# A change to a kernel

A Trainium2 kernel in raw Bass. Each change is traced through the code before it is run; then its result is given, and at the end why.

## The inputs

From the reference program:

~~~python
kernel_name = 'mk_conv_preact_d1_conv_nchw384_946706'
_drawn_inputs = setup_inputs
def setup_inputs(seed: int = 0):
    np.random.seed(seed)
    _w = jnp.asarray
    def _rec_inputs():
        import jax
        import jax.numpy as jnp
        _gk = jax.random.key(seed)
        x = -4.65e-05 + 0.9999 * jax.random.normal(jax.random.fold_in(_gk, 1), (32, 384, 64, 64), jnp.float32)
        return x
    x = _rec_inputs()
    def _L0_conv_setup():
        import jax, jax.numpy as jnp
        from jax import lax
        import numpy as np
        H, W = (64, 64)
        K = 5
        SIGMA = 0.5
        CHAN_PER_POS = 8
        INIT_STRIDE = 16
        BATCH = 32
        def _num_offsets(h, w, s):
            ny = (h - s) // s * 2 + 1
            nx = (w - s) // s * 2 + 1
            return (ny, nx, ny * nx - 1)
        def _displace(x, off_int):
            _, _, _, h, w = x.shape
            def shift_one(xp, dxy):
                dx, dy = (dxy[0], dxy[1])
                ys = jnp.arange(h) - dy
                xs = jnp.arange(w) - dx
                ym = (ys >= 0) & (ys < h)
                xm = (xs >= 0) & (xs < w)
                ysc = jnp.clip(ys, 0, h - 1)
                xsc = jnp.clip(xs, 0, w - 1)
                out = xp[:, :, ysc][:, :, :, xsc]
                return out * (ym[:, None] & xm[None, :]).astype(xp.dtype)
            return jax.vmap(shift_one, in_axes=(1, 0), out_axes=1)(x, off_int)
        key = jax.random.key(seed)
        k1, k2 = jax.random.split(key)
        ny, nx, npos = _num_offsets(H, W, INIT_STRIDE)
        C = npos * CHAN_PER_POS
        x = jax.random.normal(k1, (BATCH, C, H, W), dtype=jnp.float32)
        offs = []
        for ih in range(-(ny // 2), ny // 2 + 1):
            for iw in range(-(nx // 2), nx // 2 + 1):
                if ih == 0 and iw == 0:
                    continue
                offs.append([iw * INIT_STRIDE, ih * INIT_STRIDE])
        offset = jnp.asarray(np.array(offs, dtype=np.float32))
        offset = offset + jax.random.uniform(k2, offset.shape, dtype=jnp.float32, minval=-0.4, maxval=0.4)
        return {'x': x, 'offset': offset}
    _L0_conv_all = _L0_conv_setup()
    _L0_conv_in = {k: v for k, v in _L0_conv_all.items() if k in ('offset', )}
    del _L0_conv_all
    return {
        "x": x,
        "L0_conv_offset": _L0_conv_in["offset"],
    }
def setup_inputs(seed=0):
    import zlib
    import numpy as np
    out = dict(_drawn_inputs(seed))
    spreads = {}
    factors = {}
    for name, (base, spread) in spreads.items():
        noise = np.random.default_rng([zlib.crc32(name.encode()), seed]).standard_normal(out[name].shape)
        drawn = base * np.exp(spread * noise) if base else spread * noise
        out[name] = jnp.asarray(drawn.astype(out[name].dtype))
    for name, factor in factors.items():
        out[name] = (out[name] * factor).astype(out[name].dtype)
    return out
~~~

## The kernel

This version passes the check below.

~~~python
import concourse.bass as bass
from concourse import mybir
from contextlib import ExitStack
F32 = mybir.dt.float32
I32 = mybir.dt.int32
ALU = mybir.AluOpType
ACT = mybir.ActivationFunctionType
AX = mybir.AxisListType
BATCH, CH, HW = 32, 384, 64
P = 128
POSITIONS = 48
B = 2
LANES = 4
R = 4
BLOCKS = HW // R
SUPER = 24
NSUPER = CH // SUPER
Q = SUPER // LANES
POS = 3
QP = Q // POS
GROUPS = 2
QG = Q // GROUPS
ROW = R * HW
STEP = Q * ROW
HALF = QG * ROW
CHUNK = 2 * ROW
CHUNKS = QG
STEPS = BATCH // B
TOTAL = NSUPER * STEPS
SLOTS = 16
PAIR = 2
LEAD = 2
AHEAD = PAIR * (LEAD + 1)
RING = 4
BEHIND = 2
KINDS = R + 1
TAPS = 5
EPS = 1e-5
ROUND = 12582912.0
FAR = 200.0
OUT = 1024.0
def displaced_conv(nc: bass.Bass, x: bass.AP, offset: bass.AP, out: bass.AP):
    def tiled(a):
        return a.rearrange("(m b) (s q a) (h r) w -> m b s (a h) q (r w)", b=B, s=NSUPER, q=Q, a=LANES, r=R)
    x_t, out_t = tiled(x), tiled(out)
    off_row = offset.rearrange("(o p) k -> o (p k)", o=1)
    with ExitStack() as ctx:
        def sb(name, shape, dt=F32):
            return ctx.enter_context(nc.sbuf_tensor(name, shape, dt))
        def sem(name):
            return ctx.enter_context(nc.semaphore(name))
        xin = sb("xin", [P, SLOTS, Q, ROW])
        norm = sb("norm", [P, 2, R, Q * HW])
        y = sb("y", [P, 2, POS, R, LANES, 32])
        stats = sb("stats", [P, RING, PAIR, CHUNKS, 3 * GROUPS])
        summands = sb("summands", [P, PAIR, CHUNKS, 3 * GROUPS])
        both = sb("both", [P, 2, PAIR * GROUPS, 3])
        mean_sq = sb("mean_sq", [P, 2, PAIR * GROUPS])
        minus_mean = sb("minus_mean", [P, 2, PAIR * GROUPS])
        inner = sb("inner", [P, 2, PAIR * GROUPS])
        spread = sb("spread", [P, 2, PAIR * GROUPS])
        var = sb("var", [P, 2, PAIR * GROUPS])
        rstd = sb("rstd", [P, 2, PAIR * GROUPS])
        bias = sb("bias", [P, 2, PAIR * GROUPS])
        mhalf = sb("mhalf", [P, PAIR * GROUPS])
        ones = sb("ones", [P, P])
        next_ay = sb("next_ay", [P, POS, R, P])
        ay = sb("ay", [P, POS, R, P])
        ax = sb("ax", [P, POS, HW])
        lane_i = sb("lane_i", [P, 1], I32)
        lane = sb("lane", [P, 1])
        half_lane = sb("half_lane", [P, 1])
        low_a = sb("low_a", [P, 1])
        low = sb("low", [P, 1])
        image = sb("image", [P, 1])
        same = sb("same", [P, B])
        back = sb("back", [P, 1])
        column_i = sb("column_i", [P, P // B, B], I32)
        column = sb("column", [P, P // B, B])
        grid_i = sb("grid_i", [P, KINDS, HW], I32)
        grid = sb("grid", [P, KINDS, HW])
        src_i = sb("src_i", [P, KINDS], I32)
        src = sb("src", [P, KINDS])
        off = sb("off", [P, POSITIONS, 2])
        offc = sb("offc", [P, POSITIONS, 2])
        rnd_a = sb("rnd_a", [P, POSITIONS, 2])
        rnd = sb("rnd", [P, POSITIONS, 2])
        sub = sb("sub", [P, POSITIONS, 2])
        tap = sb("tap", [P, TAPS, POSITIONS * 2])
        tap_sq = sb("tap_sq", [P, TAPS, POSITIONS * 2])
        tap_e = sb("tap_e", [P, TAPS, POSITIONS * 2])
        tap_sum = sb("tap_sum", [P, POSITIONS, 2])
        tap_inv = sb("tap_inv", [P, POSITIONS, 2])
        shift5 = sb("shift5", [P, POSITIONS, KINDS])
        sub5 = sb("sub5", [P, POSITIONS, KINDS])
        gain = sb("gain", [P, POSITIONS])
        place5 = sb("place5", [P, POSITIONS, KINDS])
        ok_lo = sb("ok_lo", [P, POSITIONS, KINDS])
        ok_hi = sb("ok_hi", [P, POSITIONS, KINDS])
        valid5 = sb("valid5", [P, POSITIONS, KINDS])
        far5 = sb("far5", [P, POSITIONS, KINDS])
        place = sb("place", [P, POSITIONS, KINDS])
        t_int = sb("t_int", [P, POS, KINDS, HW])
        t_full = sb("t_full", [P, POS, KINDS, HW])
        t_isq = sb("t_isq", [P, POS, KINDS, HW])
        t_fsq = sb("t_fsq", [P, POS, KINDS, HW])
        t_exp = sb("t_exp", [P, POS, KINDS, HW])
        t_msk = sb("t_msk", [P, POS, KINDS, HW])
        next_ax = sb("next_ax", [P, POS, HW])
        yp = ctx.enter_context(nc.psum_tensor("yp", [P, LANES, 512], F32))
        xp = ctx.enter_context(nc.psum_tensor("xp", [P, 4, 2, ROW], F32))
        loaded = [sem(f"loaded{i}") for i in range(SLOTS)]
        stored = [sem(f"stored{i}") for i in range(SLOTS)]
        off_loaded = sem("off_loaded")
        bn_done = sem("bn_done")
        summands_free = sem("summands_free")
        copied = sem("copied")
        first_summands = sem("first_summands")
        summands_ready = sem("summands_ready")
        stat_summed = sem("stat_summed")
        first_sums = sem("first_sums")
        sums_ready = sem("sums_ready")
        small = sem("small")
        coef_ready = sem("coef_ready")
        norm0_ready = sem("norm0_ready")
        norm1_ready = sem("norm1_ready")
        norm1_free = sem("norm1_free")
        y_done = sem("y_done")
        y_ready = sem("y_ready")
        x_started = sem("x_started")
        x_done = sem("x_done")
        result0_ready = sem("result0_ready")
        result1_ready = sem("result1_ready")
        consts = sem("consts")
        filled = sem("filled")
        shifts = sem("shifts")
        prep = sem("prep")
        taps_sq = sem("taps_sq")
        taps_exp = sem("taps_exp")
        dist_ready = sem("dist_ready")
        sq_ready = sem("sq_ready")
        exp_ready = sem("exp_ready")
        made = sem("made")
        next_ax_ready = sem("next_ax_ready")
        next_ay_ready = sem("next_ay_ready")
        mats_ready = [sem(f"mats{k}_ready") for k in range(POS)]
        ax_ready = sem("ax_ready")
        block = ctx.enter_context(nc.Block())
        SMALLS = 6
        ADDS = 2
        PAIRS = TOTAL // PAIR
        SPARE = 2
        IOTAS = 2 * LANES + 1 + LANES + 2 * 2
        FILLS = 2
        def run(step):
            def superblock(c, head=False, tail=False):
                for s in range(STEPS):
                    step(c, s, head, tail)
            superblock(0, head=True)
            with nc_engine[0].Fori(1, NSUPER - 1) as c:
                superblock(c)
            superblock(NSUPER - 1, tail=True)
        nc_engine = [None]
        @block.sync
        def _(sync):
            sync.dma_start(off[:, :, :], off_row.to_broadcast([P, 2 * POSITIONS])).then_inc(off_loaded, 16)
            def load(c, s):
                for b in range(B):
                    sync.dma_start(xin[b:P:B, s], x_t[s, b, c]).then_inc(loaded[s], 16)
            for s in range(SLOTS):
                load(0, s)
            with sync.Fori(1, NSUPER) as c:
                for s in range(SLOTS):
                    sync.wait_ge(stored[s], 16 * B * c)
                    load(c, s)
            for s in range(SLOTS):
                sync.wait_ge(stored[s], 16 * B * NSUPER)
        @block.gpsimd
        def _(pool):
            nc_engine[0] = pool
            for a in range(LANES):
                rows = slice(32 * a, 32 * a + 32)
                pool.iota(grid_i[rows, 0:R, :], pattern=[[1, R], [-1, R], [-R, BLOCKS]], base=0,
                          channel_multiplier=R // B).then_inc(consts, 1)
                pool.iota(src_i[rows, 0:R], pattern=[[1, R]], base=0, channel_multiplier=R // B).then_inc(consts, 1)
                pool.iota(lane_i[rows], pattern=[[0, 1]], base=0, channel_multiplier=1).then_inc(consts, 1)
            pool.wait_ge(consts, 3 * LANES)
            pool.iota(column_i[:], pattern=[[0, P // B], [1, B]], base=0, channel_multiplier=0).then_inc(consts, 1)
            pool.wait_ge(consts, 3 * LANES + 1)
            for q in range(QP):
                rows = slice(64 * q, 64 * q + 64)
                pool.iota(grid_i[rows, R:KINDS, :], pattern=[[0, 1], [-1, HW]], base=0,
                          channel_multiplier=1).then_inc(consts, 1)
                pool.iota(src_i[rows, R:KINDS], pattern=[[0, 1]], base=0, channel_multiplier=1).then_inc(consts, 1)
            pool.wait_ge(consts, IOTAS)
            pool.memset(mhalf[:, :], -0.5).then_inc(filled, 1)
            def whole_distances(c):
                if c is 0:
                    pool.wait_ge(shifts, 1)
                else:
                    pool.wait_ge(made, c)
                pool.tensor_tensor(t_int[:], grid[:, None, :, :].to_broadcast([P, POS, KINDS, HW]),
                                   place[:, bass.ds(POS * c, POS), :].unsqueeze(3).to_broadcast([P, POS, KINDS, HW]),
                                   ALU.add).then_inc(dist_ready, 1)
            def full_distances(c):
                pool.wait_ge(dist_ready, 2 * c + 1)
                pool.tensor_tensor(t_full[:], t_int[:],
                                   sub5[:, bass.ds(POS * c, POS), :].unsqueeze(3).to_broadcast([P, POS, KINDS, HW]),
                                   ALU.add).then_inc(dist_ready, 1)
            def column_matrices(c):
                pool.wait_ge(made, c + 1)
                if c is not 0:
                    pool.wait_ge(ax_ready, STEPS * c)
                pool.tensor_tensor(next_ax[:], t_msk[:, :, R, :],
                                   gain[:, bass.ds(POS * c, POS)].unsqueeze(2).to_broadcast([P, POS, HW]),
                                   ALU.mult).then_inc(next_ax_ready, 1)
            def make_summands(pair, j, early=False):
                pool.wait_ge(bn_done, PAIR * CHUNKS * (pair + 1))
                if pair is not 0:
                    pool.wait_ge(stat_summed, pair)
                pool.sem_inc(summands_free, 1)
                source = stats[:, j].rearrange("p t n (g f) -> p (t n g) f", f=3)
                target = summands[:].rearrange("p t n (g f) -> p (t n g) f", f=3)
                pool.tensor_scalar(target[:, :, 1:3], source[:, :, 1:3], 1.0, 0.0, ALU.mult, ALU.add).then_inc(copied, 1)
                pool.wait_ge(copied, pair + 1)
                ready = pool.tensor_tensor(target[:, :, 0:1], source[:, :, 1:2], source[:, :, 1:2], ALU.mult)
                if early:
                    ready.then_inc(first_summands, 1)
                else:
                    ready.then_inc(summands_ready, PAIR)
            def coefficients(pair, v, early=False, used=True):
                mean = both[:, v, :, 1]
                if early:
                    pool.wait_ge(first_sums, pair + 1)
                else:
                    pool.wait_ge(sums_ready, PAIR * (pair - 1))
                if used:
                    pool.wait_ge(norm0_ready, PAIR * (pair - 1))
                    pool.wait_ge(norm1_ready, PAIR * (pair - 1))
                pool.tensor_tensor(mean_sq[:, v], mean, mean, ALU.mult).then_inc(small, 1)
                pool.tensor_scalar(minus_mean[:, v], mean, -1.0, 0.0, ALU.mult, ALU.add).then_inc(small, 1)
                pool.tensor_scalar(inner[:, v], both[:, v, :, 2], 2.0 / CHUNK, EPS, ALU.mult,
                                   ALU.add).then_inc(small, 1)
                pool.wait_ge(small, SMALLS * pair + 3)
                pool.tensor_tensor(spread[:, v], inner[:, v], both[:, v, :, 0], ALU.add).then_inc(small, 1)
                pool.wait_ge(small, SMALLS * pair + 4)
                pool.tensor_tensor(var[:, v], spread[:, v], mean_sq[:, v], ALU.subtract).then_inc(small, 1)
                pool.wait_ge(small, SMALLS * pair + 5)
                pool.tensor_tensor(rstd[:, v], var[:, v], mhalf[:, :], ALU.pow).then_inc(small, 1)
                pool.wait_ge(small, SMALLS * pair + 6)
                pool.tensor_tensor(bias[:, v], minus_mean[:, v], rstd[:, v], ALU.mult).then_inc(coef_ready, 1)
            def normalise(t, s, pair, first=False):
                pool.wait_ge(coef_ready, pair + 1)
                if not first:
                    pool.wait_ge(y_done, t - 1)
                pool.sem_inc(norm1_free, 1)
                cv, col = s // PAIR % 2, GROUPS * (s % PAIR) + 1
                cols = slice(QG * HW, 2 * QG * HW)
                pool.tensor_scalar(norm[:, s % 2, :, cols].rearrange("p r (q w) -> p q r w", w=HW),
                                   xin[:, s, QG:].rearrange("p q (r w) -> p q r w", w=HW),
                                   rstd[:, cv, col:col + 1], bias[:, cv, col:col + 1],
                                   ALU.mult, ALU.add).then_inc(norm1_ready, 1)
            whole_distances(0)
            full_distances(0)
            make_summands(0, 0, early=True)
            coefficients(0, 0, early=True, used=False)
            normalise(0, 0, 0, first=True)
            column_matrices(0)
            make_summands(1, 1, early=True)
            def step(c, s, head, tail):
                t, p = STEPS * c + s, STEPS // PAIR * c + s // PAIR
                if not (tail and s == STEPS - 1):
                    normalise(t + 1, (s + 1) % STEPS, STEPS // PAIR * c + (s + 1) // PAIR, first=head and s == 0)
                if head and s == 0:
                    coefficients(1, 1, early=True, used=False)
                if not (tail and s // PAIR + LEAD >= STEPS // PAIR):
                    if s % PAIR == 0:
                        make_summands(p + LEAD, (s // PAIR + LEAD) % RING)
                    else:
                        coefficients(p + LEAD, (s // PAIR + LEAD) % 2)
                if not tail:
                    if s == 2:
                        whole_distances(c + 1)
                    if s == 4:
                        full_distances(c + 1)
                    if s == 10:
                        column_matrices(c + 1)
            run(step)
        @block.vector
        def _(dve):
            nc_engine[0] = dve
            n = [0]
            def own(ins):
                n[0] += 1
                ins.then_inc(prep, 1)
            def settle():
                dve.wait_ge(prep, n[0])
            def tsc(o, i, s1, s2, op0, op1):
                own(nc.vector.tensor_scalar(o, i, s1, s2, op0, op1))
            def shift_and_fraction():
                dve.wait_ge(consts, IOTAS)
                own(nc.vector.tensor_copy(lane[:], lane_i[:]))
                own(nc.vector.tensor_copy(column[:], column_i[:]))
                own(nc.vector.tensor_copy(grid[:], grid_i[:]))
                own(nc.vector.tensor_copy(src[:], src_i[:]))
                settle()
                tsc(half_lane[:], lane[:], 0.5, -0.25, ALU.mult, ALU.add)
                settle()
                tsc(low_a[:], half_lane[:], ROUND, 0.0, ALU.add, ALU.add)
                settle()
                tsc(low[:], low_a[:], -ROUND, 0.0, ALU.add, ALU.add)
                settle()
                own(nc.vector.scalar_tensor_tensor(out=image[:], in0=low[:], scalar=-2.0, in1=lane[:],
                                                   op0=ALU.mult, op1=ALU.add))
                settle()
                own(nc.vector.tensor_copy(same[:, 1:2], image[:]))
                tsc(same[:, 0:1], image[:], -1.0, 1.0, ALU.mult, ALU.add)
                tsc(back[:], image[:], -float(R // B), 0.0, ALU.mult, ALU.add)
                settle()
                nc.vector.tensor_scalar(ones[:].rearrange("p (n b) -> p n b", b=B), column[:], image[:, 0:1],
                                        1.0 / (CHUNKS * P // B), ALU.is_equal, ALU.mult).then_inc(filled, 1)
                tsc(grid[:, 0:R], grid[:, 0:R], back[:, 0:1], 0.0, ALU.add, ALU.add)
                tsc(src[:, 0:R], src[:, 0:R], back[:, 0:1], 0.0, ALU.add, ALU.add)
                dve.wait_ge(off_loaded, 16)
                tsc(offc[:], off[:], FAR, -FAR, ALU.min, ALU.max)
                settle()
                tsc(rnd_a[:], offc[:], ROUND, 0.0, ALU.add, ALU.add)
                settle()
                tsc(rnd[:], rnd_a[:], -ROUND, 0.0, ALU.add, ALU.add)
                settle()
                own(nc.vector.tensor_tensor(sub[:], offc[:], rnd[:], ALU.subtract))
                for kind in range(KINDS):
                    own(nc.vector.tensor_copy(shift5[:, :, kind], rnd[:, :, 1 if kind < R else 0]))
                settle()
                for kind in range(KINDS):
                    own(nc.vector.tensor_copy(sub5[:, :, kind], sub[:, :, 1 if kind < R else 0]))
                for k in range(TAPS):
                    tsc(tap[:, k, :], sub[:].rearrange("p n k -> p (n k)"), float(k - TAPS // 2), 0.0, ALU.add, ALU.add)
                own(nc.vector.tensor_tensor(place5[:], shift5[:],
                                            src[:, None, :].to_broadcast([P, POSITIONS, KINDS]), ALU.add))
                settle()
                nc.vector.engine_nop().then_inc(taps_sq, 1)
                tsc(ok_lo[:], place5[:], 0.0, 0.0, ALU.is_ge, ALU.add)
                tsc(ok_hi[:], place5[:], float(HW - 1), 0.0, ALU.is_le, ALU.add)
                settle()
                own(nc.vector.tensor_tensor(valid5[:], ok_lo[:], ok_hi[:], ALU.mult))
                settle()
                tsc(far5[:], valid5[:], -OUT, OUT, ALU.mult, ALU.add)
                settle()
                own(nc.vector.tensor_tensor(place[:], shift5[:], far5[:], ALU.add))
                settle()
                nc.vector.engine_nop().then_inc(shifts, 1)
            def gain_sums():
                dve.wait_ge(taps_exp, 1)
                own(nc.vector.tensor_reduce(tap_sum[:].rearrange("p n k -> p (n k)"),
                                            tap_e[:].rearrange("p t m -> p m t"), AX.X, ALU.add))
            def all_gains():
                settle()
                own(nc.vector.reciprocal(tap_inv[:], tap_sum[:]))
                settle()
                own(nc.vector.tensor_tensor(gain[:], tap_inv[:, :, 0], tap_inv[:, :, 1], ALU.mult))
                settle()
            def values(c):
                dve.wait_ge(exp_ready, c + 1)
                if c is not 0:
                    dve.wait_ge(next_ax_ready, c)
                    dve.wait_ge(next_ay_ready, B * c)
                nc.vector.scalar_tensor_tensor(out=t_msk[:].rearrange("p a k w -> p (a k w)"),
                                               in0=t_isq[:].rearrange("p a k w -> p (a k w)"), scalar=4.0,
                                               in1=t_exp[:].rearrange("p a k w -> p (a k w)"),
                                               op0=ALU.is_le, op1=ALU.mult).then_inc(made, 1)
            def swap_rows(c):
                if c is not 0:
                    dve.wait_ge(y_done, STEPS * c)
                dve.wait_ge(next_ay_ready, B * (c + 1))
                for k in range(POS):
                    nc.vector.tensor_copy(ay[:, k], next_ay[:, k]).then_inc(mats_ready[k], STEPS)
            def swap_columns(c):
                dve.wait_ge(next_ax_ready, c + 1)
                if c is not 0:
                    dve.wait_ge(x_done, ADDS * STEPS * c)
                nc.vector.tensor_copy(ax[:], next_ax[:]).then_inc(ax_ready, STEPS)
            def statistics(c, s, n, pair=None):
                if n == 0:
                    dve.wait_ge(loaded[s], 16 * B * (c + 1))
                if pair is not None:
                    if isinstance(pair, int) and pair < RING + LEAD:
                        dve.wait_ge(first_summands, pair - RING + 1)
                    else:
                        dve.wait_ge(summands_ready, PAIR * (pair - RING + 1 - LEAD))
                nc.vector.bn_stats(stats[:, s // PAIR % RING, s % PAIR, n, :],
                                   xin[:, s].rearrange("p (g q) f -> p q f g", g=GROUPS)[:, n]).then_inc(bn_done, 1)
            def sums(pair, v, early=False, read=False):
                if read:
                    dve.wait_ge(coef_ready, pair - 1)
                dve.wait_ge(stat_summed, pair + 1)
                ready = nc.vector.tensor_reduce(
                    both[:, v].rearrange("p (t g) f -> p t (g f)", t=PAIR),
                    xp[:, 3, 1, 0:PAIR * GROUPS * 9].rearrange("p (t n e) -> p t e n", t=PAIR, n=CHUNKS), AX.X, ALU.add)
                if early:
                    ready.then_inc(first_sums, 1)
                else:
                    ready.then_inc(sums_ready, PAIR)
            def add_x(t, s, part):
                dve.wait_ge(x_done, ADDS * t + part + 1)
                if part == 0:
                    at = xin[:, s, 4:6, :]
                    nc.vector.tensor_tensor(at, xp[:, 2:4, 0], at, ALU.add).then_inc(result0_ready, 1)
                else:
                    at = xin[:, s, 0:4, :].rearrange("p (k h) f -> p h k f", h=QP)
                    nc.vector.tensor_tensor(at, xp[:, 0:2], at, ALU.add).then_inc(result1_ready, 1)
            def all_statistics(s):
                for part in range(CHUNKS):
                    statistics(0, s, part)
            shift_and_fraction()
            nc.vector.engine_nop().then_inc(result0_ready, SPARE)
            nc.vector.engine_nop().then_inc(result1_ready, SPARE)
            all_statistics(0)
            all_statistics(1)
            gain_sums()
            sums(0, 0, early=True)
            all_gains()
            values(0)
            all_statistics(2)
            swap_columns(0)
            swap_rows(0)
            all_statistics(3)
            sums(1, 1, early=True)
            all_statistics(4)
            all_statistics(5)
            def step(c, s, head, tail):
                t, p = STEPS * c + s, STEPS // PAIR * c + s // PAIR
                start = head and s == 0
                far = (s + AHEAD) % STEPS
                c_far = c + (s + AHEAD) // STEPS
                more = not (tail and s + AHEAD >= STEPS)
                s_old = (s - 1) % SLOTS
                ring_used = far % PAIR == 0 and not (head and s + AHEAD < PAIR * RING)
                if more:
                    statistics(c_far, far, 0, p + LEAD + 1 if ring_used else None)
                    statistics(c_far, far, 1)
                if s == STEPS - 1 and not tail:
                    swap_rows(c + 1)
                if not start:
                    add_x(t - 1, s_old, 0)
                if more:
                    statistics(c_far, far, 2)
                if not start:
                    add_x(t - 1, s_old, 1)
                if s == 0 and not head:
                    swap_columns(c)
                if s % PAIR == 0 and not (tail and s // PAIR + LEAD >= STEPS // PAIR):
                    sums(p + LEAD, (s // PAIR + LEAD) % 2, read=True)
                if not tail and s == 9:
                    values(c + 1)
            run(step)
            for part in range(ADDS):
                add_x(TOTAL - 1, STEPS - 1, part)
        @block.scalar
        def _(act):
            nc_engine[0] = act
            act.wait_ge(taps_sq, 1)
            nc.scalar.activation(tap_sq[:], tap[:], ACT.Square).then_inc(taps_sq, 1)
            act.wait_ge(taps_sq, 2)
            nc.scalar.activation(tap_e[:], tap_sq[:], ACT.Exp, scale=-2.0).then_inc(taps_exp, 1)
            def square(c, part):
                source, target = ((t_int, t_isq), (t_full, t_fsq))[part]
                act.wait_ge(dist_ready, 2 * c + part + 1)
                nc.scalar.activation(target[:], source[:], ACT.Square).then_inc(sq_ready, 1)
            def exponential(c):
                act.wait_ge(sq_ready, 2 * c + 2)
                nc.scalar.activation(t_exp[:], t_fsq[:], ACT.Exp, scale=-2.0).then_inc(exp_ready, 1)
            def fill_rows(c, part):
                if part == 0:
                    act.wait_ge(made, c + 1)
                    if c is not 0:
                        act.wait_ge(mats_ready[POS - 1], STEPS * c)
                nc.scalar.activation(next_ay[:].rearrange("p n r (m b) -> p n (r m) b", b=B)[:, :, :, part],
                                     t_msk[:, :, 0:R].rearrange("p n r m -> p n (r m)"), ACT.Identity,
                                     scale=same[:, part:part + 1]).then_inc(next_ay_ready, 1)
            def normalise(t, s, pair, first):
                act.wait_ge(coef_ready, pair + 1)
                if not first:
                    act.wait_ge(y_done, t - 1)
                cv, col = s // PAIR % 2, GROUPS * (s % PAIR)
                cols = slice(0, QG * HW)
                nc.scalar.activation(norm[:, s % 2, :, cols].rearrange("p r (q w) -> p q r w", w=HW),
                                     xin[:, s, 0:QG].rearrange("p q (r w) -> p q r w", w=HW),
                                     ACT.Identity, bias=bias[:, cv, col:col + 1],
                                     scale=rstd[:, cv, col:col + 1]).then_inc(norm0_ready, 1)
            def copy_y(t, v, first):
                act.wait_ge(y_done, t + 1)
                if not first:
                    act.wait_ge(x_done, ADDS * (t - 1))
                nc.scalar.activation(y[:, v].rearrange("p k r a m -> p a (k r) m"),
                                     yp[:, :, 0:POS * P].rearrange("p a (n m) -> p a n m", m=32),
                                     ACT.Copy).then_inc(y_ready, 1)
            square(0, 0)
            square(0, 1)
            exponential(0)
            act.wait_ge(filled, FILLS)
            for part in range(B):
                fill_rows(0, part)
            normalise(0, 0, 0, True)
            def store(c, s, t):
                act.wait_ge(result0_ready, SPARE + t + 1)
                act.wait_ge(result1_ready, SPARE + t + 1)
                for b in range(B):
                    act.dma_start(out_t[s, b, c], xin[b:P:B, s]).then_inc(stored[s], 16)
            def step(c, s, head, tail):
                t = STEPS * c + s
                if not (tail and s == STEPS - 1):
                    normalise(t + 1, (s + 1) % STEPS, STEPS // PAIR * c + (s + 1) // PAIR, head and s == 0)
                copy_y(t, s % 2, head and s <= 1)
                if s >= BEHIND:
                    store(c, s - BEHIND, t - BEHIND)
                elif not head:
                    store(c - 1, s - BEHIND + STEPS, t - BEHIND)
                if not tail:
                    if s == 4:
                        square(c + 1, 0)
                    if s == 6:
                        square(c + 1, 1)
                    if s == 7:
                        exponential(c + 1)
                    if 10 <= s < 10 + B:
                        fill_rows(c + 1, s - 10)
            run(step)
            for s in range(STEPS - BEHIND, STEPS):
                store(NSUPER - 1, s, TOTAL - STEPS + s)
        @block.tensor
        def _(pe):
            def sum_stats():
                nc.tensor.matmul(xp[:, 3, 1, 0:PAIR * GROUPS * 9], ones[:, :],
                                 summands[:].rearrange("p t n s -> p (t n s)"),
                                 start=True, stop=True).then_inc(stat_summed, 1)
            def y_product(k, v):
                for r in range(R):
                    for a in range(LANES):
                        rows = slice(32 * a, 32 * a + 32)
                        last = nc.tensor.matmul(yp[:, a, P * k:P * (k + 1)], norm[rows, v, r, P * k:P * (k + 1)],
                                                ay[rows, k, r, :], start=(r == 0), stop=(r == R - 1))
                if k == POS - 1:
                    last.then_inc(y_done, 1)
            def x_product(k, v):
                for r in range(R):
                    for h, m in ((0, 0), (1, 0), (0, 1), (1, 1)):
                        rows, outs = slice(64 * h, 64 * h + 64), slice(64 * m, 64 * m + 64)
                        last = nc.tensor.matmul(xp[outs, 2 * (k // 2) + h, k % 2, HW * r:HW * (r + 1)],
                                                y[rows, v, k, r].rearrange("p a m -> p (a m)")[:, outs], ax[rows, k],
                                                start=True, stop=True)
                if k > 0:
                    last.then_inc(x_done, 1)
            def x_products(v, results):
                pe.sem_inc(x_started, 1)
                x_product(2, v)
                pe.wait_ge(result1_ready, results)
                pe.sem_inc(x_started, 1)
                x_product(0, v)
                x_product(1, v)
            def begin_y(number, evicted):
                if evicted is not None:
                    pe.wait_ge(y_ready, evicted)
                pe.wait_ge(norm0_ready, number)
                pe.wait_ge(mats_ready[0], number)
                y_product(0, 0)
            def two_steps(one, head=False, more=True, last=False):
                two, three = one + 1, one + 2
                if not isinstance(one, int):
                    two, three = pe.snap(two), pe.snap(three)
                pe.wait_ge(norm1_ready, one)
                pe.wait_ge(mats_ready[1], one)
                y_product(1, 0)
                pe.wait_ge(mats_ready[2], one)
                y_product(2, 0)
                if not head:
                    pe.wait_ge(result0_ready, one)
                    x_products(1, one)
                    if more:
                        pe.wait_ge(summands_ready, one)
                        pe.wait_ge(result0_ready, two)
                        sum_stats()
                pe.wait_ge(y_ready, one)
                pe.wait_ge(norm0_ready, two)
                y_product(0, 1)
                pe.wait_ge(norm1_ready, two)
                y_product(1, 1)
                y_product(2, 1)
                if head:
                    pe.wait_ge(first_summands, LEAD)
                    sum_stats()
                    pe.wait_ge(first_sums, LEAD)
                    pe.wait_ge(summands_ready, one)
                    sum_stats()
                if more:
                    pe.wait_ge(sums_ready, one)
                pe.wait_ge(ax_ready, one)
                pe.wait_ge(result0_ready, two)
                x_products(0, two)
                if not last:
                    begin_y(three, two)
            pe.wait_ge(filled, FILLS)
            pe.wait_ge(first_summands, 1)
            sum_stats()
            begin_y(1, None)
            two_steps(1, head=True)
            with pe.Fori(PAIR + 1, PAIR * (PAIRS - LEAD) + 1, PAIR) as one:
                two_steps(one)
            for p in range(PAIRS - LEAD, PAIRS):
                two_steps(PAIR * p + 1, more=False, last=p == PAIRS - 1)
            pe.wait_ge(y_ready, TOTAL)
            pe.wait_ge(result0_ready, TOTAL + 1)
            x_products(1, TOTAL + 1)
_INS = ["x", "L0_conv_offset"]
def kernel(**inputs):
    import numpy as _np
    import concourse.bacc as _bacc
    from concourse import mybir as _mybir
    from concourse.bass_utils import run_bass_kernel_spmd as _run
    nc = _bacc.Bacc("TRN2", target_bir_lowering=False, num_devices=1)
    arrays, args = {}, []
    for name in _INS:
        a = _np.ascontiguousarray(inputs[name])
        arrays[f"in_{name}_dram"] = a
        args.append(nc.dram_tensor(f"in_{name}_dram", a.shape, _mybir.dt.from_np(a.dtype), kind="ExternalInput").ap())
    args.append(nc.dram_tensor("out_dram", (BATCH, CH, HW, HW), F32, kind="ExternalOutput").ap())
    displaced_conv(nc, *args)
    r = _run(nc, [arrays], core_ids=[0])
    return r.results[0]["out_dram"]
~~~

## The check

Each version is built for the chip and then run in the instruction-level simulator with its race detector on. The run must end, and the outputs must be finite and agree with the reference within bounds. A version can fail by a data race, a semaphore race, a deadlock, NaN or inf, wrong values, a read of memory that it has not written, or a refusal by the build. The simulator fills memory that was never written with NaN and refuses most reads of bytes that still belong to an earlier tile.

## Change 1, to the kernel above

~~~diff
--- before.py
+++ after.py
@@ -127,6 +127,7 @@
         norm1_free = sem("norm1_free")
         y_done = sem("y_done")
         y_ready = sem("y_ready")
+        last_lane_ready = sem("last_lane_ready")
         x_started = sem("x_started")
         x_done = sem("x_done")
         result0_ready = sem("result0_ready")
@@ -267,12 +268,11 @@
             normalise(0, 0, 0, first=True)
             column_matrices(0)
             make_summands(1, 1, early=True)
+            coefficients(1, 1, early=True, used=False)
             def step(c, s, head, tail):
                 t, p = STEPS * c + s, STEPS // PAIR * c + s // PAIR
                 if not (tail and s == STEPS - 1):
                     normalise(t + 1, (s + 1) % STEPS, STEPS // PAIR * c + (s + 1) // PAIR, first=head and s == 0)
-                if head and s == 0:
-                    coefficients(1, 1, early=True, used=False)
                 if not (tail and s // PAIR + LEAD >= STEPS // PAIR):
                     if s % PAIR == 0:
                         make_summands(p + LEAD, (s // PAIR + LEAD) % RING)
@@ -409,6 +409,10 @@
                 else:
                     at = xin[:, s, 0:4, :].rearrange("p (k h) f -> p h k f", h=QP)
                     nc.vector.tensor_tensor(at, xp[:, 0:2], at, ALU.add).then_inc(result1_ready, 1)
+            def copy_last_lane(t, v):
+                dve.wait_ge(y_done, t + 1)
+                nc.vector.tensor_copy(y[:, v].rearrange("p k r a m -> p a (k r) m")[:, LANES - 1],
+                                      yp[:, LANES - 1, 0:POS * P].rearrange("p (n m) -> p n m", m=32)).then_inc(last_lane_ready, 1)
             def all_statistics(s):
                 for part in range(CHUNKS):
                     statistics(0, s, part)
@@ -422,9 +426,9 @@
             all_gains()
             values(0)
             all_statistics(2)
+            all_statistics(3)
             swap_columns(0)
             swap_rows(0)
-            all_statistics(3)
             sums(1, 1, early=True)
             all_statistics(4)
             all_statistics(5)
@@ -439,6 +443,7 @@
                 if more:
                     statistics(c_far, far, 0, p + LEAD + 1 if ring_used else None)
                     statistics(c_far, far, 1)
+                copy_last_lane(t, s % 2)
                 if s == STEPS - 1 and not tail:
                     swap_rows(c + 1)
                 if not start:
@@ -492,8 +497,8 @@
                 act.wait_ge(y_done, t + 1)
                 if not first:
                     act.wait_ge(x_done, ADDS * (t - 1))
-                nc.scalar.activation(y[:, v].rearrange("p k r a m -> p a (k r) m"),
-                                     yp[:, :, 0:POS * P].rearrange("p a (n m) -> p a n m", m=32),
+                nc.scalar.activation(y[:, v].rearrange("p k r a m -> p a (k r) m")[:, 0:LANES - 1],
+                                     yp[:, 0:LANES - 1, 0:POS * P].rearrange("p a (n m) -> p a n m", m=32),
                                      ACT.Copy).then_inc(y_ready, 1)
             square(0, 0)
             square(0, 1)
@@ -561,6 +566,7 @@
             def begin_y(number, evicted):
                 if evicted is not None:
                     pe.wait_ge(y_ready, evicted)
+                    pe.wait_ge(last_lane_ready, evicted)
                 pe.wait_ge(norm0_ready, number)
                 pe.wait_ge(mats_ready[0], number)
                 y_product(0, 0)
@@ -581,14 +587,13 @@
                         pe.wait_ge(result0_ready, two)
                         sum_stats()
                 pe.wait_ge(y_ready, one)
+                pe.wait_ge(last_lane_ready, one)
                 pe.wait_ge(norm0_ready, two)
                 y_product(0, 1)
                 pe.wait_ge(norm1_ready, two)
                 y_product(1, 1)
                 y_product(2, 1)
                 if head:
-                    pe.wait_ge(first_summands, LEAD)
-                    sum_stats()
                     pe.wait_ge(first_sums, LEAD)
                     pe.wait_ge(summands_ready, one)
                     sum_stats()
@@ -602,6 +607,9 @@
             pe.wait_ge(filled, FILLS)
             pe.wait_ge(first_summands, 1)
             sum_stats()
+            pe.wait_ge(first_sums, 1)
+            pe.wait_ge(first_summands, 2)
+            sum_stats()
             begin_y(1, None)
             two_steps(1, head=True)
             with pe.Fori(PAIR + 1, PAIR * (PAIRS - LEAD) + 1, PAIR) as one:
@@ -609,6 +617,7 @@
             for p in range(PAIRS - LEAD, PAIRS):
                 two_steps(PAIR * p + 1, more=False, last=p == PAIRS - 1)
             pe.wait_ge(y_ready, TOTAL)
+            pe.wait_ge(last_lane_ready, TOTAL)
             pe.wait_ge(result0_ready, TOTAL + 1)
             x_products(1, TOTAL + 1)
 _INS = ["x", "L0_conv_offset"]
~~~

### Trace

1. The diff, hunk by hunk.
 - New semaphore `last_lane_ready`.
 - Pool: `coefficients(1, 1, early=True, used=False)` moves from after `normalise` in step 0 to the prelude, after `make_summands(1, 1)`. Touches `both`, `small`, `coef_ready`.
 - DVE: new `copy_last_lane`, reading `yp[:, 3]` and writing lane 3 of `y[:, v]`.
 - DVE prelude: `all_statistics(3)` goes before `swap_columns(0)` and `swap_rows(0)`.
 - DVE step: `copy_last_lane(t, s % 2)` after two statistics and before `swap_rows`/`add_x`.
 - ACT: `copy_y` shrinks to lanes 0 to 2.
 - PE: waits on `last_lane_ready` beside each `y_ready` wait; the pair-1 `sum_stats` moves to the PE prelude, after `first_sums` 1 and `first_summands` 2.

2. Shapes and banks. `yp` is [P, 4, 512] fp32, so 2 KiB per lane and one bank per lane; `xp` is four more banks, 8 in all. The ACT operand is 3 x 12 x 32 on both sides, DVE's is 12 x 32 on both sides. (k r) merges because the k stride is 4 x the r stride. DVE may read fp32 in PSUM and write SBUF. ACT reads banks 0 to 2 and DVE bank 3 at the same time; the Trainium skill's PSUM page makes a collision a matter of the same bank and quadrant, so this pair is disjoint.

3. Does PE write `yp` bank 3 while DVE reads it? DVE starts after `y_done >= t+1`, incremented on the last matmul of `y_product(2, v)`, and matmuls complete in program order by the TensorE page. The next writer, `y_product(0, 1)`, follows `last_lane_ready >= one`, and `begin_y(three, two)` waits for `two`. For one=1: DVE's copy of t=0 gives 1, then y_product(0,1); the copy of t=1 gives 2, then begin_y(3). For one=255 the first wait is 255, and the final wait is TOTAL. Both directions are covered.

4. Is lane 3 of `y` ready before each x product? `x_products(0, two)` reads y[0] after `last_lane_ready >= one`. `x_products(1, one)` reads y[1] of the preceding step, whose copy was awaited by the `begin_y` that closed the previous call. The last `x_products(1, TOTAL+1)` has its own wait. All four lanes are written by then.

5. Overwriting `y[:, v]`: ACT has `x_done >= ADDS*(t-1)`, while `copy_last_lane` waits on no `x_done`. Can it overwrite y[v] while the x products of t-2 read it? DVE's preceding step t-1 ran `add_x(t-2, ..., 1)`, which waited for `ADDS*(t-2)+2 = 2(t-1)`, the same number. At t=2: step 1 ran add_x(0,1), waiting for 2; x_product(1) of step 0 gives 2. At t=16: step 15 ran add_x(14,1), waiting for 30. At t=255: step 254 waited for 508. For t=0 and 1 no reader exists. The queue wait stands ahead of the copy, so the missing line is replaced exactly by `dve.wait_ge(x_done, ADDS * t + part + 1)`.

6. Can the copy, placed before `add_x(t-1)`, block a cycle? Take even t, one=t+1. PE raises y_done to t+1 before `x_products(1, one)`, so its needs lie earlier: last_lane t (step t-1), norms, `mats_ready`. Next PE needs result0 >= one, meaning t-1 adds, through add_x(t-2), done in step t-1. `sum_stats` then needs result0 >= t+2, which is add_x(t-1, 0) after the copy in step t, and x_done for it comes from PE's x_product(2). It also needs `summands_ready >= one`, made from bn_done 6(p+3), i.e. statistics through t+5, complete by step t-1. Then DVE's `sums(p+2)` passes.

7. Odd step t+1: the copy waits y_done t+2. PE has passed sum_stats and needs last_lane t+1 (step t) and norms. Pool's normalise(t+1) needs y_done t and coefficients from earlier sums. `x_products(0, two)` needs `sums_ready >= one`, from step t, and result0 >= t+2, already given. No loop closes here.

8. Superblock boundary, t=16c+15: the copy waits y_done 16(c+1), the value `swap_rows(c+1)` needs anyway. PE's `begin_y` for 16(c+1)+1 needs mats after that; before it, x_products(0) needs adds only through 16c+13. At t=16(c+1), `swap_columns` follows add_x(t-1, 1), and PE needs ax only at `x_products(0, two)`, later than y_done t+1.

9. Prelude run. Pool: summands(0), coefficients(0) wait first_sums 1, normalise, column_matrices(0), make_summands(1) wait bn_done 12 and stat_summed 1. DVE gives 12 after statistics of slots 0 to 3, which now need only loads. Had statistics(3) come after the swaps it would still run; earlier is harmless. PE's second sum_stats waits first_summands 2. DVE passes swap_columns(0) on next_ax_ready 1 and swap_rows(0) on next_ay_ready 2, both independent of pair 1, then sums(1) on stat_summed 2 gives first_sums 2. Pool's coefficients(1) waits for 2 and gives coef_ready 2. Each engine's need is produced by an earlier instruction.

10. Is bank 3 of `xp` safe for the moved sum_stats? Write 0, DVE read, `first_sums >= 1`, write 1, DVE read, and the pair-2 write follows the retained `pe.wait_ge(first_sums, LEAD)`. Summands: make_summands(1) needs stat_summed 1, make_summands(2) needs stat_summed 2. The removed `first_summands, LEAD` wait moved with its matmul, as 2.

11. Counts in coefficients(1): six `small` increments from pair 0, so the waits 9 to 12 match. It writes slot v=1, and normalise(0) and normalise(1) read slot 0. `sums(2)` waits coef_ready 1 before rewriting both[:,0]; `sums(3)` waits 2.

12. Step 0 in the head: DVE copy waits y_done 1, given before PE's last_lane wait; then sums(2) waits stat_summed 3, which needs PE's y of step 1, last_lane 1 (given), and summands(2) from bn_done 18, given in the prelude. PE proceeds.

13. Semaphore form: `last_lane_ready` has one incrementing engine, one at a time, never cleared; 256 of them exist and far fewer are used. All 256 steps copy, tail included, matching TOTAL.

14. Weighing: the riskiest new access is DVE's unguarded-looking write into lane 3 of `y`, closed by the previous step's `add_x(t-2, 1)` wait of 2(t-1). No fault follows from the other places; values are the same copies by another engine. The forecast is that the version passes.

Verdict before the run: it passes the check (chance of passing: 92 in 100).

### Result

The version passed the check. It also gave the right result on a Trainium2 chip.

## Why change 1 passed

A near version deadlocked:

~~~text
DeadlockException: Deadlock detected!
simulate(): machine quiescent with 23 timeline(s) still parked — deadlock:
  core 0 I-1273: parked on SemWait { wait: SyncWait { sync_type: semaphore, id: 138, ant_name: Some("stat_summed"), wait_mode: sem_ge_imm, wait_value: Some(2), wait_reg: None }, receive_overhead_ns: 7 }
  core 0 I-2068: parked on SemWait { wait: SyncWait { sync_type: semaphore, id: 142, ant_name: Some("coef_ready"), wait_mode: sem_ge_imm, wait_value: Some(2), wait_reg: None }, receive_overhead_ns: 4 }
[cut]
~~~

From that version to this one:

~~~diff
--- before.py
+++ after.py
@@ -269,10 +269,9 @@
             column_matrices(0)
             make_summands(1, 1, early=True)
+            coefficients(1, 1, early=True, used=False)
             def step(c, s, head, tail):
                 t, p = STEPS * c + s, STEPS // PAIR * c + s // PAIR
                 if not (tail and s == STEPS - 1):
                     normalise(t + 1, (s + 1) % STEPS, STEPS // PAIR * c + (s + 1) // PAIR, first=head and s == 0)
-                if head and s == 0:
-                    coefficients(1, 1, early=True, used=False)
                 if not (tail and s // PAIR + LEAD >= STEPS // PAIR):
                     if s % PAIR == 0:
@@ -428,7 +427,7 @@
             values(0)
             all_statistics(2)
+            all_statistics(3)
             swap_columns(0)
             swap_rows(0)
-            all_statistics(3)
             sums(1, 1, early=True)
             all_statistics(4)
@@ -596,6 +595,4 @@
                 y_product(2, 1)
                 if head:
-                    pe.wait_ge(first_summands, LEAD)
-                    sum_stats()
                     pe.wait_ge(first_sums, LEAD)
                     pe.wait_ge(summands_ready, one)
@@ -610,4 +607,7 @@
             pe.wait_ge(filled, FILLS)
             pe.wait_ge(first_summands, 1)
+            sum_stats()
+            pe.wait_ge(first_sums, 1)
+            pe.wait_ge(first_summands, 2)
             sum_stats()
             begin_y(1, None)
~~~

The tight place is the start-up, because `copy_last_lane` makes PE wait for DVE. In `two_steps(1, head=True)` PE now waits for `last_lane_ready` 1 before `y_product(0, 1)`. DVE gives that value only in step 0, behind its prelude line `sums(1, 1, early=True)`, which waits for `stat_summed` 2.

Here PE issues the second `sum_stats()` before `begin_y(1, None)`. It needs only `first_sums` 1 and `first_summands` 2, and neither depends on a y product. DVE therefore leaves the prelude, and `copy_last_lane(0, 0)` can run.

The near version kept that `sum_stats()` in the head branch, after `pe.wait_ge(last_lane_ready, one)`. PE needed DVE's step 0, while DVE needed PE's later matmul. The message shows a wait for `stat_summed` 2, likely DVE in `sums(1, 1, early=True)`. It also shows one for `coef_ready` 2, likely ACT at its `normalise` of t=2, starved because Pool's `coefficients(1, 1, ...)` lacks `first_sums` 2. The PE wait is not among the printed lines; the code supplies it.

The rule comes from the code: on each in-order queue, an increment must not stand behind a wait that depends on it. In steady state the `y` overwrite is guarded by the previous step's `add_x`, whose `x_done` wait equals 2(t-1).

The trace in hindsight. The forecast was right. Steps 9 and 12 decided it: the first runs the prelude with the moved `sum_stats()` and reaches `first_sums` 2, the second shows that the copy of step 0 and PE's wait for it both proceed. Step 5 closes the overwrite of `y`; its values 2, 30 and 508 recount correctly. Step 10 closes the reuse of the statistics bank and of `summands`. No step's conclusion is false, but step 9's "need only loads" is loose: on DVE's queue `all_statistics(3)` still stands behind the waits of `gain_sums()`, `sums(0, 0, early=True)` and `values(0)`, none of which depends on pair 1 or on a y product. The pass settles steps 6 to 8, where the cycle test across even, odd and boundary steps was argued by hand, and the chip run gave the right result as well.

To carry over. When part of one engine's work moves to another engine and a new wait is added for it, run the prelude by hand: check that nothing the new producer waits for in its prelude is issued by the consumer only after the new wait.
